# Rework of the key-projection prologue in the cross-attention kernel: context load, scratch aliasing, three-way bf16 key split shared by ScalarE and VectorE, and regrouped score rows in DRAM

A Trainium2 kernel in raw Bass, reviewed for correctness before it was run.

## The reference

~~~python
import numpy as np
import jax
import jax.numpy as jnp
def _softmax(x, axis=-1):
    return jax.nn.softmax(x, axis=axis)
def _gelu(x):
    return jax.nn.gelu(x, approximate=True)
def _silu(x):
    return jax.nn.silu(x)
def _sigmoid(x):
    return jax.nn.sigmoid(x)
def _layernorm(x, axis=-1, eps=1e-05):
    m = jnp.mean(x, axis=axis, keepdims=True)
    v = jnp.var(x, axis=axis, keepdims=True)
    return (x - m) / jnp.sqrt(v + eps)
def _scatter_add(tgt, idx, src, axis=0):
    return tgt.at[idx].add(src)
def _segment_sum(src, seg, n):
    return jax.ops.segment_sum(src, seg, n)
kernel_name = 'mk_xattn_ffn_d1_seqx_r8_d71348'
def setup_inputs(seed: int=0):
    np.random.seed(seed)
    _w = jnp.asarray
    def _rec_inputs():
        import jax
        import jax.numpy as jnp
        _rk = jax.random.key(seed)
        x = -0.0002928 + 1 * jax.random.normal(jax.random.fold_in(_rk, 1), (1, 1024, 128), jnp.float32)
        _lenS = 1024 - jax.random.randint(jax.random.fold_in(_rk, 7), (1,), 0, max(1, 1024 // 4) + 1, jnp.int32)
        _lenS2 = 6404 - jax.random.randint(jax.random.fold_in(_rk, 8), (1,), 0, max(1, 6404 // 4) + 1, jnp.int32)
        _ctx_1024P = jax.random.normal(jax.random.fold_in(_rk, 11), (1, 16, 128), jnp.float32)
        _ctx_1024c = jax.random.dirichlet(jax.random.fold_in(_rk, 511), 0.3 * jnp.ones((16,), jnp.float32), (1, 6404))
        _ctx_1024t = jnp.einsum('bsk,bkd->bsd', _ctx_1024c, _ctx_1024P)
        _ctx_1024t = _ctx_1024t * jax.lax.rsqrt(jnp.mean(jnp.square(_ctx_1024t)) + 1e-12) * 0.953939
        ctx_1024 = -1.39393e-06 + 0.999914 * (_ctx_1024t + 0.3 * jax.random.normal(jax.random.fold_in(_rk, 611), (1, 6404, 128), jnp.float32))
        _validS = jnp.arange(1024)[None, :] < _lenS[:, None]
        _validS2 = jnp.arange(6404)[None, :] < _lenS2[:, None]
        _causal = jnp.tril(jnp.ones((1024, 1024), dtype=bool))
        mask_SxS2_bk1 = jnp.broadcast_to(_validS2[0:1, :], (1024, 6404))
        return (x, ctx_1024, mask_SxS2_bk1)
    x, ctx_1024, mask_SxS2_bk1 = _rec_inputs()
    def _L0_xattn_setup():
        import jax, jax.numpy as jnp
        import numpy as np
        B, S, D, H = (2, 256, 128, 16)
        HW = D // H
        MASK_FILL = -100000000.0
        key0 = jax.random.key(seed)
        ks = jax.random.split(key0, 12)
        inp = {'query': jax.random.normal(ks[0], (B, S, D), jnp.float32), 'key': jax.random.normal(ks[1], (B, S, D), jnp.float32), 'value': jax.random.normal(ks[2], (B, S, D), jnp.float32), 'mask': jax.random.randint(ks[3], (S, S), 0, 2).astype(jnp.bool_), 'Wq': jax.random.normal(ks[4], (H, HW, D), jnp.float32) * 0.02, 'bq': jnp.zeros((H, HW), jnp.float32), 'Wk': jax.random.normal(ks[5], (H, HW, D), jnp.float32) * 0.02, 'bk': jnp.zeros((H, HW), jnp.float32), 'Wv': jax.random.normal(ks[6], (H, HW, D), jnp.float32) * 0.02, 'bv': jnp.zeros((H, HW), jnp.float32), 'Wo': jax.random.normal(ks[7], (D, H, HW), jnp.float32) * 0.02, 'bo': jnp.zeros((D,), jnp.float32)}
        return inp
    _L0_xattn_all = _L0_xattn_setup()
    _L0_xattn_in = {k: v for k, v in _L0_xattn_all.items() if k in ('Wq', 'bq', 'Wk', 'bk', 'Wv', 'bv', 'Wo', 'bo')}
    del _L0_xattn_all
    def _L0_ffn_setup():
        import jax, jax.numpy as jnp
        import numpy as np
        H, I, E_ROUTED, TOP_K = (128, 352, 7, 2)
        B, S = (4, 256)
        def _expert(h, g, u, d):
            return jnp.einsum('...i,hi->...h', jax.nn.silu(h @ g.T) * (h @ u.T), d)
        key = jax.random.key(seed)
        ks = jax.random.split(key, 10)
        sc = 0.02
        return {'x': jax.random.normal(ks[0], (B, S, H), dtype=jnp.float32), 'sg': jax.random.normal(ks[1], (I, H), dtype=jnp.float32) * sc, 'su': jax.random.normal(ks[2], (I, H), dtype=jnp.float32) * sc, 'sd': jax.random.normal(ks[3], (H, I), dtype=jnp.float32) * sc, 'rg': jax.random.normal(ks[4], (E_ROUTED, I, H), dtype=jnp.float32) * sc, 'ru': jax.random.normal(ks[5], (E_ROUTED, I, H), dtype=jnp.float32) * sc, 'rd': jax.random.normal(ks[6], (E_ROUTED, H, I), dtype=jnp.float32) * sc, 'wr': jax.random.normal(ks[7], (E_ROUTED, H), dtype=jnp.float32) * sc, 'rb': jnp.zeros((E_ROUTED,), dtype=jnp.float32)}
    _L0_ffn_all = _L0_ffn_setup()
    _L0_ffn_in = {k: v for k, v in _L0_ffn_all.items() if k in ('sg', 'su', 'sd', 'rg', 'ru', 'rd', 'wr', 'rb')}
    del _L0_ffn_all
    return {'x': x, 'ctx_1024': ctx_1024, 'mask_SxS2_bk1': mask_SxS2_bk1, 'L0_xattn_Wq': _L0_xattn_in['Wq'], 'L0_xattn_bq': _L0_xattn_in['bq'], 'L0_xattn_Wk': _L0_xattn_in['Wk'], 'L0_xattn_bk': _L0_xattn_in['bk'], 'L0_xattn_Wv': _L0_xattn_in['Wv'], 'L0_xattn_bv': _L0_xattn_in['bv'], 'L0_xattn_Wo': _L0_xattn_in['Wo'], 'L0_xattn_bo': _L0_xattn_in['bo'], 'L0_ffn_sg': _L0_ffn_in['sg'], 'L0_ffn_su': _L0_ffn_in['su'], 'L0_ffn_sd': _L0_ffn_in['sd'], 'L0_ffn_rg': _L0_ffn_in['rg'], 'L0_ffn_ru': _L0_ffn_in['ru'], 'L0_ffn_rd': _L0_ffn_in['rd'], 'L0_ffn_wr': _L0_ffn_in['wr'], 'L0_ffn_rb': _L0_ffn_in['rb']}
def reference(x, ctx_1024, mask_SxS2_bk1, L0_xattn_Wq, L0_xattn_bq, L0_xattn_Wk, L0_xattn_bk, L0_xattn_Wv, L0_xattn_bv, L0_xattn_Wo, L0_xattn_bo, L0_ffn_sg, L0_ffn_su, L0_ffn_sd, L0_ffn_rg, L0_ffn_ru, L0_ffn_rd, L0_ffn_wr, L0_ffn_rb):
    import jax
    import jax.numpy as jnp
    def _L0_xattn_ref(query, key, value, mask, Wq, bq, Wk, bk, Wv, bv, Wo, bo):
        import jax, jax.numpy as jnp
        import numpy as np
        B, S, D, H = (2, 256, 128, 16)
        HW = D // H
        MASK_FILL = -100000000.0
        q = jnp.einsum('bsd,hwd->bhsw', query, Wq) + bq[:, None, :]
        k = jnp.einsum('btd,hwd->bhtw', key, Wk) + bk[:, None, :]
        v = jnp.einsum('btd,hwd->bhtw', value, Wv) + bv[:, None, :]
        logits = jnp.einsum('bhsw,bhtw->bhst', q, k)
        logits = jnp.where(mask, MASK_FILL, logits)
        score = jax.nn.softmax(logits, axis=-1)
        attn = jnp.einsum('bhst,bhtw->bhsw', score, v) / jnp.sqrt(jnp.float32(HW))
        out = jnp.einsum('bhsw,ohw->bso', attn, Wo) + bo
        return out
    def _L0_ffn_ref(x, sg, su, sd, rg, ru, rd, wr, rb):
        import jax, jax.numpy as jnp
        import numpy as np
        H, I, E_ROUTED, TOP_K = (128, 352, 7, 2)
        B, S = (4, 256)
        def _expert(h, g, u, d):
            return jnp.einsum('...i,hi->...h', jax.nn.silu(h @ g.T) * (h @ u.T), d)
        shared_out = _expert(x, sg, su, sd)
        logits = x @ wr.T + rb
        probs = jax.nn.softmax(logits, axis=-1)
        scores, idx = jax.lax.top_k(probs, TOP_K)
        scores = scores / scores.sum(axis=-1, keepdims=True)
        w = jnp.sum(scores[..., None] * jax.nn.one_hot(idx, E_ROUTED, dtype=x.dtype), axis=-2)
        out = shared_out
        for e in range(E_ROUTED):
            out = out + w[..., e:e + 1] * _expert(x, rg[e], ru[e], rd[e])
        return out
    x = x + _L0_xattn_ref(_layernorm(x, axis=-1), ctx_1024, ctx_1024, mask_SxS2_bk1, L0_xattn_Wq, L0_xattn_bq, L0_xattn_Wk, L0_xattn_bk, L0_xattn_Wv, L0_xattn_bv, L0_xattn_Wo, L0_xattn_bo)
    x = x + _L0_ffn_ref(_layernorm(x, axis=-1), L0_ffn_sg, L0_ffn_su, L0_ffn_sd, L0_ffn_rg, L0_ffn_ru, L0_ffn_rd, L0_ffn_wr, L0_ffn_rb)
    return x
_drawn_inputs = setup_inputs
def setup_inputs(seed=0):
    import zlib
    import numpy as np
    out = dict(_drawn_inputs(seed))
    spreads = {'L0_xattn_bq': (0.0, 0.8),
     'L0_xattn_bk': (0.0, 0.8),
     'L0_xattn_bv': (0.0, 0.8),
     'L0_xattn_bo': (0.0, 0.1),
     'L0_ffn_rb': (0.0, 0.8)}
    factors = {'ctx_1024': 7.0,
     'L0_xattn_Wq': 8.0,
     'L0_xattn_Wk': 8.0,
     'L0_xattn_Wv': 6.277,
     'L0_xattn_Wo': 4.663,
     'L0_ffn_sg': 5.295,
     'L0_ffn_su': 4.881,
     'L0_ffn_sd': 4.889,
     'L0_ffn_rg': 8.0,
     'L0_ffn_ru': 8.0,
     'L0_ffn_rd': 8.0,
     'L0_ffn_wr': 8.0}
    for name, (base, spread) in spreads.items():
        noise = np.random.default_rng([zlib.crc32(name.encode()), seed]).standard_normal(out[name].shape)
        drawn = base * np.exp(spread * noise) if base else spread * noise
        out[name] = jnp.asarray(drawn.astype(out[name].dtype))
    for name, factor in factors.items():
        out[name] = (out[name] * factor).astype(out[name].dtype)
    return out
~~~

## The kernel before

This version passed the check below.

Parts that the change does not touch are left out, as marked.

~~~python
from contextlib import ExitStack
import concourse.bass as bass
from concourse import mybir
F32 = mybir.dt.float32
BF16 = mybir.dt.bfloat16
I32 = mybir.dt.int32
U8 = mybir.dt.uint8
ALU = mybir.AluOpType
ACT = mybir.ActivationFunctionType
AX = mybir.AxisListType.X
P = 128
KT = 128
BLK = 2 * KT
HW = 8
PARTS = 3
Q_TERM = (0, 1, 2, 0, 1, 0)
K_TERM = (0, 0, 0, 1, 1, 2)
MASK_ROW = len(Q_TERM) * HW
MAX_ROW = MASK_ROW + 1
HALF = 64
BIG = float(2.0 ** 100)
FLOOR = -1.0e9
def padded_keys(T):
    return -(-T // BLK) * BLK
def xattn_moe(nc, x, ctxT, mask, wqT, bq, wkT, bk, wvT, bv, woT, bo, gu, dn, wrT, rb, out, T):
    S, D = x.shape
    QT = S // P
    QC = S // 512
    TP = ctxT.shape[1]
    NB = TP // BLK
    NT = TP // KT
    H = D // HW
    NP = H // 2
    STAGES = NP + 2
    E, _, I2 = gu.shape
    I = I2 // 2
    ER = E - 1
    ICH = [(o, min(P, I - o)) for o in range(0, I, P)]
    NI = len(ICH)
    PIECES = [(t, min(8, NT - t)) for t in range(0, NT, 8)]
    MW = 8 * KT // 4
    assert D == P and QC == 2 and QT == 8 and H == 16 and NI == 3 and E % 2 == 0 and NB % 2 == 0
    k_scr = nc.dram_tensor("k_scr", (H, MAX_ROW, TP), BF16, kind="Internal").ap()
    v_scr = nc.dram_tensor("v_scr", (NT, KT, H * (HW + 1)), F32, kind="Internal").ap()
    q_scr = nc.dram_tensor("q_scr", (PARTS, D, S), BF16, kind="Internal").ap()
    m_scr = nc.dram_tensor("m_scr", (NP, PARTS, 2 * QT, P), BF16, kind="Internal").ap()
    with ExitStack() as ctx:
        def sb(name, shape, dt=F32):
            return ctx.enter_context(nc.sbuf_tensor(name, shape, dt))
        def sem(name):
            return ctx.enter_context(nc.semaphore(name))
        PS = ctx.enter_context(nc.psum_tensor("PS", [P, 8, 512], F32))
        SM = 2
        OB = 6
        x_sb = sb("x_sb", [P, QT, D])
        mask_sb = sb("mask_sb", [P, QT, TP], U8)
        mask_and = sb("mask_and", [P, TP // 4], I32)
        mask_or = sb("mask_or", [P, TP // 4], I32)
        flags_bf = sb("flags_bf", [P, 2, TP], BF16)
        o_sb = flags_bf[:, :, :].rearrange("p a k -> p (a k)")[:, 0:NP * 1024].bitcast(F32) \
            .rearrange("p (s q) -> p s q", s=NP)
        m_ring = mask_and[:, 0:QT * KT].bitcast(BF16).rearrange("p (b t k) -> p b t k", b=2, t=QT)
        acc = mask_or[:, 0:S].bitcast(F32).rearrange("p (t d) -> p t d", t=QT)
        ctx_all = sb("ctx_all", [P, TP])
        tree = [[ctx_all[:, o + n:o + n + w].bitcast(I32) for n, w in ((0, 4 * MW), (4 * MW, 2 * MW))]
                for o in (0, 6 * MW)]
        q_parts = ctx_all[:, 4096:4096 + PARTS * S // 2].bitcast(BF16).rearrange("p (j q) -> p j q", j=PARTS)
        prob = ctx_all[:, 0:4096].rearrange("p (b v q) -> p b v q", b=2, v=2 * QC)
        k_parts = sb("k_parts", [P, PARTS, TP], BF16)
        late = k_parts[:, :, :].rearrange("p j k -> p (j k)").bitcast(F32)
        sizes = (2 * NI * 512, 2 * 512, 2 * I2, 2 * NI * D, 6 * QT * ER, NP * 16, NP * 16)
        ends = [sum(sizes[:n + 1]) for n in range(len(sizes))]
        hid = late[:, 0:ends[0]].rearrange("p (c n q) -> p c n q", c=2, n=NI)
        sg = late[:, ends[0]:ends[1]].rearrange("p (b q) -> p b q", b=2)
        w_gu = late[:, ends[1]:ends[2]].rearrange("p (b i) -> p b i", b=2)
        w_dn = late[:, ends[2]:ends[3]].rearrange("p (b n o) -> p b n o", b=2, n=NI)
        rt = late[:, ends[3]:ends[4]].rearrange("p (n t e) -> p n t e", n=6, t=QT)
        none_l = late[:, ends[4]:ends[5]]
        den = late[:, ends[5]:ends[6]]
        q_st = sb("q_st", [P, NP, S], BF16)
        wq_sb = sb("wq_sb", [P, D])
        wk_sb = sb("wk_sb", [P, D])
# ... lines 83 to 85 left out
        bq_sb = sb("bq_sb", [P, 1])
        bk_sb = sb("bk_sb", [P, 1])
        bv_sb = sb("bv_sb", [P, D])
        bo_sb = sb("bo_sb", [P, D])
# ... lines 90 to 94 left out
        zeros_b = sb("zeros_b", [P, 512], BF16)
        q_rows = sb("q_rows", [1 + PARTS, S], BF16)
        blk_idx = sb("blk_idx", [1, NB], I32)
        blk_idx_f = sb("blk_idx_f", [1, NB])
        e_rank = sb("e_rank", [P, ER], I32)
        e_rank_f = sb("e_rank_f", [P, ER])
        tmp_a = sb("tmp_a", [P, QT, D])
        tmp_b = sb("tmp_b", [P, QT, D])
        xnT = sb("xnT", [P, S])
        st8 = sb("st8", [P, 6, QT])
        flag = sb("flag", [P, 3, NT])
        row = sb("row", [1, 4, 2 * NB])
        ctl = sb("ctl", [1, 3], I32)
        mrow_bf = sb("mrow_bf", [NT, KT], BF16)
        ctx_blk = sb("ctx_blk", [P, BLK])
        k32 = sb("k32", [P, BLK])
        kr1 = sb("kr1", [P, BLK])
        v_blk = sb("v_blk", [P, 2, H, HW + 1])
        csum = sb("csum", [P, 1])
        csum_b = sb("csum_b", [P, P])
        k_ring = sb("k_ring", [P, 2, 2, 2, BLK], BF16)
        v_ring = sb("v_ring", [P, 2, 2 * (HW + 1)])
        tile_max = sb("tile_max", [P, 2, 2 * QT])
        run_max = sb("run_max", [P, 32])
        maxT = sb("maxT", [P, 32])
        max_r = sb("max_r", [P, 32])
        max_p = sb("max_p", [P, PARTS, 32], BF16)
        rs = sb("rs", [P, 6, QT])
        w_all = sb("w_all", [P, E, QT])
        w_cur = sb("w_cur", [P, 2, QT])
        x_in = sem("x_in")
        mask_in = [sem(f"mask_in{n}") for n in range(len(PIECES))]
        mask_tree = sem("mask_tree")
        mask_cast = sem("mask_cast")
        ctx_in = sem("ctx_in")
        ctx_full = sem("ctx_full")
        q_weights = sem("q_weights")
        small_in = sem("small_in")
        consts = sem("consts")
        dve_step = sem("dve_step")
        act_step = sem("act_step")
        pe_step = sem("pe_step")
        csum_done = sem("csum_done")
        q_stored = sem("q_stored")
        q_stacked = sem("q_stacked")
        q_rows_in = sem("q_rows_in")
        mrow_stored = sem("mrow_stored")
        ctl_ready = sem("ctl_ready")
        ctx_copied = sem("ctx_copied")
        k_mm = sem("k_mm")
        v_mm = sem("v_mm")
        k_split = sem("k_split")
        v_evac = sem("v_evac")
        v_stored = sem("v_stored")
        k_stored = sem("k_stored")
        q_zeroed = sem("q_zeroed")
        k_in = sem("k_in")
        v_in = [sem("v_in0"), sem("v_in1")]
        tile_done = sem("tile_done")
        mask_tile = sem("mask_tile")
        sc_ready = sem("sc_ready")
        exp_done = sem("exp_done")
        sm_ready = sem("sm_ready")
        max_done = sem("max_done")
        max_init = sem("max_init")
        max_fold = sem("max_fold")
# ... lines 161 to 172 left out
        N_CONST = 15
        N_SMALL = 8
        def pair_slice(L):
            if L < 2:
                return slice(L, L + 3, 2), None, 0
            if L < NP:
                return slice(L - 2, L + 1, 2), 0, 1
            return slice(L - 4, L - 1, 2), 1, None
        V_XN1 = 8
        V_QPARTS = 13
        V_FLAG = 16
        V_MROW = 17
        V_NORM = 34
        V_ATT = 41
        V_ATT_T = 42
        V_XN2 = 51
        V_XN2_T = 52
        V_GAP = 65
        def block_of(it, first):
            return nc.s_assert_within(it + first, 0, NB - 1, skip_runtime_bounds_check_because="it < NB - first")
        block = ctx.enter_context(nc.Block())
        @block.sync
        def _(sp):
            sp.sem_inc(v_stored, 16)
            sp.dma_start(x_sb[:, :, :], x.rearrange("(t p) d -> p t d", p=P)).then_inc(x_in, 16)
            sp.dma_start(wq_sb[:, :], wqT).then_inc(q_weights, 16)
            sp.dma_start(bq_sb[:, :], bq).then_inc(q_weights, 16)
            for n, (t0, nt) in enumerate(PIECES):
                cols = slice(t0 * KT, (t0 + nt) * KT)
                sp.dma_start(mask_sb[:, :, cols], mask.rearrange("(t p) k -> p t k", p=P)[:, :, cols]) \
                    .then_inc(mask_in[n], 16)
            sp.wait_ge(dve_step, V_QPARTS)
            sp.dma_start(q_scr.rearrange("j r q -> r j q"), q_parts[:, :, :]).then_inc(q_stored, 16)
            sp.wait_ge(q_stored, 16)
            sp.wait_ge(q_zeroed, 2)
            q_src = q_scr.rearrange("j (p h w) q -> j h w p q", h=2, w=HW)
            for h in range(2):
                for t, j in enumerate(Q_TERM):
                    r0 = h * HALF + t * HW
                    sp.dma_start(q_st[r0:r0 + HW, :, :], q_src[j, h]).then_inc(q_stacked, 16)
            sp.wait_ge(dve_step, V_MROW)
            sp.dma_start(k_scr[:, MASK_ROW, :].rearrange("h (t k) -> t h k", k=KT),
                         mrow_bf[:, :].unsqueeze(1).to_broadcast([NT, H, KT])).then_inc(mrow_stored, 16)
            sp.wait_ge(ctl_ready, 1)
            first = sp.value_load(ctl[0:1, 0:1], min_val=0, max_val=NB - 1)
            nblk = sp.value_load(ctl[0:1, 2:3], min_val=1, max_val=NB)
            with sp.Fori(0, nblk) as it:
                cols = bass.ds(block_of(it, first) * BLK, BLK)
                sp.dma_start(ctx_all[:, cols], ctxT[:, cols]).then_inc(ctx_in, 16)
            with sp.Fori(0, nblk) as it:
                blk = block_of(it, first)
                sp.wait_ge(v_evac, it + 2)
                sp.dma_start(v_scr[bass.ds(blk * 2, 2), :, :].rearrange("t k n -> k t n"),
                             v_blk[:, :, :, :].rearrange("p t h w -> p t (h w)")).then_inc(v_stored, 16)
                sp.wait_ge(k_split, it * 5 + (5 + 5))
                for t, j in enumerate(K_TERM):
                    sp.dma_start(k_scr[:, t * HW:(t + 1) * HW, bass.ds(blk * BLK, BLK)],
                                 k_parts[:, j, bass.ds(blk * BLK, BLK)]).then_inc(k_stored, 16)
            v_flat = v_scr.rearrange("t k n -> (t k n)")
            k_src = k_scr.rearrange("(p h) r k -> h r p k", h=2)
            for L in range(STAGES):
                pairs, _, _ = pair_slice(L)
                pairs_n = len(range(NP)[pairs])
                s = max(L - 2, 0)
                with sp.Fori(0, nblk) as it:
                    blk = block_of(it, first)
                    g = sp.snap(it + nblk * L)
                    slot = sp.snap(g & 1)
                    started = sp.snap((g >> 1) * 8 + slot * 4 + 1)
                    t2 = sp.snap((it + nblk * s) * 2)
                    sp.wait_ge(sm_ready, started)
                    for h in range(2):
                        sp.dma_start(k_ring[h * HALF:h * HALF + MAX_ROW, bass.ds(slot, 1), :, h, :]
                                     .rearrange("r a u k -> r (a u) k")[:, 0:pairs_n, :],
                                     k_src[h, :, pairs, bass.ds(blk * BLK, BLK)]).then_inc(k_in, 16)
                    if L >= 2:
                        n0 = s * 2 * (HW + 1)
                        for b in range(2):
                            sp.wait_ge(tile_done, t2 + (b + 1))
                            sp.dma_start(v_ring[:, b, :],
                                         v_scr[bass.ds(blk * 2 + b, 1), :, n0:n0 + 2 * (HW + 1)]
                                         .rearrange("t k n -> k (t n)")).then_inc(v_in[b], 16)
            def load_expert(e, b):
                sp.dma_start(w_gu[:, b, :], gu[bass.ds(e, 1), :, :].rearrange("e d i -> d (e i)")) \
                    .then_inc(w_in[b], 16)
                sp.dma_start(w_dn[:, b, 0:2, :],
                             dn[bass.ds(e, 1), 0:2 * P, :].rearrange("e (c i) o -> i (e c) o", i=P)) \
                    .then_inc(w_in[b], 16)
                sp.dma_start(w_dn[0:ICH[2][1], b, 2, :],
                             dn[bass.ds(e, 1), 2 * P:I, :].rearrange("e i o -> i (e o)")).then_inc(w_in[b], 16)
            load_expert(0, 0)
            load_expert(1, 1)
# ... lines 265 to 274 left out
        def _(pool):
# ... lines 276 to 281 left out
            const(nc.gpsimd.memset(neg_ident[:, :], 0.0))
            pool.wait_ge(consts, 2)
            const(nc.gpsimd.affine_select(out=ident[:, :], in_=ident[:, :], compare_op=ALU.not_equal, fill=1.0,
                                          base=0, pattern=[[-1, P]], channel_multiplier=1))
# ... lines 286 to 291 left out
            const(nc.gpsimd.memset(v_blk[:, :, :, :], 1.0))
            const(nc.gpsimd.iota(blk_idx[:, :], pattern=[[1, NB]], base=-(NB - 1), channel_multiplier=0))
            const(nc.gpsimd.iota(e_rank[:, :], pattern=[[-1, ER]], base=ER, channel_multiplier=0))
            const(nc.gpsimd.memset(k_ring[:, :, :, :, :], 0.0))
            pool.wait_ge(consts, N_CONST - 3)
            const(nc.gpsimd.memset(q_rows[0:1, :], 1.0))
            for h in range(2):
                const(nc.gpsimd.memset(k_ring[h * HALF + 32:(h + 1) * HALF, :, :, h, :], -1.0))
            assert made == N_CONST
            for h in range(2):
                nc.gpsimd.memset(q_st[h * HALF + 32:(h + 1) * HALF, :, :], 0.0).then_inc(q_zeroed, 1)
            pool.wait_ge(consts, N_CONST)
            pool.wait_ge(q_zeroed, 2)
            for h in range(2):
                r0 = h * HALF + MASK_ROW
                pool.dma_start(q_st[r0:r0 + 1 + PARTS, :, :],
                               q_rows[:, :].unsqueeze(1).to_broadcast([1 + PARTS, NP, S])).then_inc(q_rows_in, 16)
            pool.wait_ge(ctl_ready, 1)
            first = pool.value_load(ctl[0:1, 0:1], min_val=0, max_val=NB - 1)
            mixed = pool.value_load(ctl[0:1, 1:2], min_val=0, max_val=1)
            nblk = pool.value_load(ctl[0:1, 2:3], min_val=1, max_val=NB)
            all_in = pool.snap(nblk * 16)
            with pool.Fori(0, nblk) as it:
                blk = block_of(it, first)
                pool.wait_ge(ctx_in, all_in)
                pool.wait_ge(v_mm, it + 1)
                nc.gpsimd.tensor_copy(ctx_blk[:, :], ctx_all[:, bass.ds(blk * BLK, BLK)]).then_inc(ctx_copied, 1)
            pool.wait_ge(k_stored, nblk * (16 * len(K_TERM)))
            pool.wait_ge(v_stored, nblk * 16 + 16)
            pool.wait_ge(mrow_stored, 16)
            pool.sem_inc(sm_ready, 4)
            pool.sem_inc(tile_done, 2)
            for L in range(STAGES):
                with pool.If(mixed > 0):
                    with pool.Fori(0, nblk) as it:
                        blk = block_of(it, first)
                        u4 = pool.snap((it + nblk * L) * 4)
                        for b in range(2):
                            pool.wait_ge(sm_ready, u4 + (2 * b + 2))
                            nc.gpsimd.tensor_copy(m_ring[:, b, :, :],
                                                  mask_sb[:, :, bass.ds(blk * BLK + b * KT, KT)]) \
                                .then_inc(mask_tile, 1)
                if L < NP:
                    pool.wait_ge(max_split, 5 * (L + 1))
                    for b in range(4):
                        pool.dma_start(m_scr[L, :, :, 32 * b:32 * b + 32].rearrange("j c q -> c j q"),
                                       max_p[32 * b:32 * b + 2 * QT, :, :]).then_inc(max_stored, 16)
                    pool.wait_ge(max_stored, 64 * (L + 1))
                    for h in range(2):
                        r0 = h * HALF + MAX_ROW
                        pool.dma_start(q_st[r0:r0 + PARTS, L, :].rearrange("j (t q) -> j t q", t=QT),
                                       m_scr[L, :, h:2 * QT:2, :]) \
                            .then_inc(max_in, 16)
        @block.scalar
        def _(act):
            for dst, src in ((wk_sb[:, :], wkT), (bk_sb[:, :], bk),
                             (wv_sb[:, :], wvT), (wo_sb[:, :], woT), (wr_sb[:, :], wrT),
                             (bv_sb[:, :], bv.to_broadcast([P, D])), (bo_sb[:, :], bo.to_broadcast([P, D])),
                             (rb_sb[:, :], rb.to_broadcast([P, ER]))):
                act.dma_start(dst, src).then_inc(small_in, 16)
            act.sem_inc(exp_done, 4)
            act.sem_inc(v_evac, 1)
            done = 0
            def step(ins):
# ... lines 356 to 358 left out
            def std_dev(v_at):
                act.wait_ge(dve_step, v_at)
                step(nc.scalar.activation(st8[:, 3, :], st8[:, 2, :], ACT.Sqrt))
            std_dev(V_XN1 - 2)
            for c in range(QC):
                act.wait_ge(pe_step, c + 1)
                step(nc.scalar.activation(xnT[:, c * 512:(c + 1) * 512], PS[:, c, :], ACT.Copy))
            for n, (t0, nt) in enumerate(PIECES):
                act.wait_ge(mask_tree, 6 * (n + 1))
                for a, m in enumerate((mask_and, mask_or)):
                    nc.scalar.activation(flags_bf[:, a, t0 * KT:(t0 + nt) * KT],
                                         m[:, t0 * KT // 4:(t0 + nt) * KT // 4].bitcast(U8),
                                         ACT.Copy).then_inc(mask_cast, 1)
            act.wait_ge(ctl_ready, 1)
            nblk = act.value_load(ctl[0:1, 2:3], min_val=1, max_val=NB)
            act.wait_ge(consts, N_CONST)
            with act.Fori(0, nblk) as it:
                act.wait_ge(v_mm, it + 2)
                act.wait_ge(v_stored, it * 16 + 16)
                nc.scalar.activation(v_blk[:, :, :, 0:HW],
                                     PS[:, 1, 0:2 * D].rearrange("p (t h w) -> p t h w", t=2, w=HW),
                                     ACT.Copy).then_inc(v_evac, 1)
            act.wait_ge(ctx_copied, nblk)
            act.wait_ge(max_done, 2 + 1)
            for n in range(NB // 2):
                cols = slice(2 * n * BLK, 2 * (n + 1) * BLK)
                act.dma_start(ctx_all[:, cols], ctxT[:, cols]).then_inc(ctx_full, 16)
                act.wait_ge(ctx_full, 16 * (n + 1))
            nc.scalar.activation(ctx_all[:, :], ctx_all[:, :], ACT.Copy, accum_out=csum[:, :]).then_inc(csum_done, 1)
            act.wait_ge(csum_done, 1)
            for L in range(2, STAGES):
                s = L - 2
                with act.Fori(0, nblk) as it:
                    t2 = act.snap((it + nblk * s) * 2)
                    e8 = act.snap(t2 * 4)
                    for b in range(2):
                        act.wait_ge(tile_done, t2 + (b + 1))
                        for v in range(2 * QC):
                            act.wait_ge(sc_ready, e8 + (4 * b + v + 1))
                            nc.scalar.activation(prob[:, b, v, :], PS[:, v % 2, :],
                                                 ACT.Exp).then_inc(exp_done, 1)
                act.wait_ge(tile_done, nblk * (2 * (s + 1)) + 2)
                nc.scalar.activation(o_sb[:, s, :], PS[:, OB + s % 2, :], ACT.Copy).then_inc(o_evac, 1)
            act.wait_ge(pe_step, 17)
            step(nc.scalar.activation(xnT[:, 0:512], PS[:, 0, :], ACT.Copy))
            std_dev(V_XN2 - 2)
            act.wait_ge(pe_step, 20)
            step(nc.scalar.activation(xnT[:, 0:512], PS[:, 0, :], ACT.Copy))
            act.wait_ge(dve_step, V_GAP)
            step(nc.scalar.activation(rs[:, 3, :], rs[:, 2, :], ACT.Exp))
            assert done == 7, done
            with act.Fori(0, E // 2) as i:
                for b in range(2):
                    for c in range(QC):
                        for ic, (_, n) in enumerate(ICH):
                            k = 6 * b + 3 * c + ic
                            act.wait_ge(gu_ready, i * 12 + (k + 1))
                            nc.scalar.activation(sg[0:n, k % 2, :], PS[0:n, k % 2, :], ACT.Silu) \
                                .then_inc(silu_done, 1)
        @block.tensor
        def _(pe):
# ... lines 420 to 424 left out
            def transpose_tiles(src, c, bank):
                for j in range(4):
                    last = nc.tensor.transpose(PS[:, bank, j * P:(j + 1) * P], src[:, 4 * c + j, :], ident[:, :])
                step(last)
            pe.sem_inc(y_ready, 2)
            pe.sem_inc(v_mm, 1)
            pe.wait_ge(consts, N_CONST)
            pe.wait_ge(dve_step, V_XN1)
# ... lines 433 to 435 left out
            for c in range(QC):
                pe.wait_ge(act_step, 2 + c)
                step(nc.tensor.matmul(PS[:, 2 + c, :], wq_sb[:, :], xnT[:, c * 512:(c + 1) * 512],
                                      start=True, stop=True))
            for n, (t0, nt) in enumerate(PIECES):
                pe.wait_ge(mask_cast, 2 * (n + 1))
                for a in range(2):
# ... lines 443 to 448 left out
            step(nc.tensor.transpose(PS[0:NT, 6, 0:P], flag[:, 0, :], ident[:, :]))
            step(nc.tensor.matmul(PS[0:1, 5, 0:2 * NT], ones_f[:, :], flag[:, 1:3, :].rearrange("p a t -> p (a t)"),
                                  start=True, stop=True))
            pe.wait_ge(small_in, 16 * N_SMALL)
            pe.wait_ge(ctl_ready, 1)
            mixed = pe.value_load(ctl[0:1, 1:2], min_val=0, max_val=1)
            nblk = pe.value_load(ctl[0:1, 2:3], min_val=1, max_val=NB)
            with pe.Fori(0, nblk) as it:
                pe.wait_ge(ctx_copied, it + 1)
                pe.wait_ge(k_split, it * 5 + 1)
                nc.tensor.matmul(PS[:, 0, 0:BLK], wk_sb[:, :], ctx_blk[:, :], start=True, stop=True) \
                    .then_inc(k_mm, 1)
                pe.wait_ge(v_evac, it + 1)
                for t in range(2):
                    last = nc.tensor.matmul(PS[:, 1, t * D:(t + 1) * D], ctx_blk[:, t * KT:(t + 1) * KT],
                                            wv_sb[:, :], start=True, stop=True)
                last.then_inc(v_mm, 1)
            pe.wait_ge(k_split, nblk * 5 + 5)
            pe.wait_ge(v_evac, nblk + 1)
            pe.wait_ge(q_stacked, 16 * 2 * len(Q_TERM))
            pe.wait_ge(q_rows_in, 32)
            def attention_blocks(L, masked):
                _, exp_at, max_at = pair_slice(L)
                s = L - 2
                def chunk_scores(k_at, e8, b, c):
                    for h in range(2):
                        pe.wait_ge(exp_done, e8 + (4 * b + 2 * c + h + 1 + 2))
                        last = nc.tensor.matmul(PS[:, h, :], k_tile(k_at, b, exp_at)[:, h, :],
                                                q_st[:, s, c * 512:(c + 1) * 512],
                                                start=True, stop=not masked)
                        if masked:
# ... lines 480 to 484 left out
                def max_scores(k_at, u4, b, tiles):
                    for t in tiles:
                        u, j = divmod(t, 4)
                        if j == 0:
                            pe.wait_ge(max_done, u4 + (2 * b + u + 1))
                        scores = PS[:, SM + 2 * u + j // 2, j % 2 * BLK:(j % 2 + 1) * BLK]
                        last = nc.tensor.matmul(scores.rearrange("p (h k) -> p h k", h=2),
                                                q_st[:, L, t * P:(t + 1) * P], k_tile(k_at, b, max_at),
                                                start=True, stop=not masked)
                        if masked:
# ... lines 495 to 616 left out
        def _(dve):
# ... lines 618 to 624 left out
            def per_tile(v):
                return v.unsqueeze(2).to_broadcast([P, QT, D])
            def mark(value):
                assert done == value, (done, value)
            def layernorm(src, root):
                step(nc.vector.tensor_reduce(st8[:, 0, :], src[:, :, :], AX, ALU.add))
                step(nc.vector.tensor_scalar(st8[:, 1, :], st8[:, 0, :], -1.0 / D, None, ALU.mult))
                step(nc.vector.tensor_tensor(tmp_b[:, :, :], src[:, :, :], per_tile(st8[:, 1, :]), ALU.add))
                step(nc.vector.tensor_tensor(tmp_a[:, :, :], tmp_b[:, :, :], tmp_b[:, :, :], ALU.mult))
                step(nc.vector.tensor_reduce(st8[:, 0, :], tmp_a[:, :, :], AX, ALU.add))
                step(nc.vector.tensor_scalar(st8[:, 2, :], st8[:, 0, :], 1.0 / D, 1e-5, ALU.mult, ALU.add))
                dve.wait_ge(act_step, root)
                step(nc.vector.reciprocal(st8[:, 4, :], st8[:, 3, :]))
                step(nc.vector.tensor_tensor(tmp_b[:, :, :], tmp_b[:, :, :], per_tile(st8[:, 4, :]), ALU.mult))
            dve.sem_inc(k_split, 5)
            dve.wait_ge(x_in, 16)
            layernorm(x_sb, 1)
            mark(V_XN1)
            def mask_piece(n):
                t0, nt = PIECES[n]
                w0, w = t0 * KT // 4, nt * KT // 4
                pairs = ((mask_and, tree[0], ALU.bitwise_and), (mask_or, tree[1], ALU.bitwise_or))
                dve.wait_ge(mask_in[n], 16)
                words = mask_sb[:, :, t0 * KT:(t0 + nt) * KT].bitcast(I32)
                for m, (four, _), op in pairs:
                    four = four.rearrange("p (t w) -> p t w", t=4)[:, :, 0:w]
                    nc.vector.tensor_tensor(four, words[:, 0:4, :], words[:, 4:8, :], op).then_inc(mask_tree, 1)
                for a, (m, (four, two), op) in enumerate(pairs):
                    dve.wait_ge(mask_tree, 6 * n + 1 + a)
                    four = four.rearrange("p (t w) -> p t w", t=4)[:, :, 0:w]
                    two = two.rearrange("p (t w) -> p t w", t=2)[:, :, 0:w]
                    nc.vector.tensor_tensor(two, four[:, 0:2, :], four[:, 2:4, :], op).then_inc(mask_tree, 1)
                for a, (m, (_, two), op) in enumerate(pairs):
                    dve.wait_ge(mask_tree, 6 * n + 3 + a)
                    two = two.rearrange("p (t w) -> p t w", t=2)[:, :, 0:w]
# ... lines 660 to 665 left out
            rest = tmp_a[:, :, :].rearrange("p t d -> p (t d)")
            step(nc.vector.tensor_scalar(q32, PS[:, 2:4, :].rearrange("p c q -> p (c q)"), bq_sb[:, :], None, ALU.add))
            step(nc.vector.tensor_copy(q_parts[:, 0, :], q32))
            step(nc.vector.tensor_tensor(rest, q32, q_parts[:, 0, :], ALU.subtract))
            step(nc.vector.tensor_copy(q_parts[:, 1, :], rest))
# ... lines 671 to 674 left out
            dve.wait_ge(pe_step, 5)
            step(nc.vector.tensor_scalar(flag[:, 0, :], PS[:, 4, 0:NT], P - 0.5, None, ALU.is_ge))
            step(nc.vector.tensor_scalar(flag[:, 1, :], flag[:, 0, :], -1.0, 1.0, ALU.mult, ALU.add))
            step(nc.vector.scalar_tensor_tensor(flag[:, 2, :], PS[:, 4, NT:2 * NT], 0.5, flag[:, 0, :],
                                                ALU.is_ge, ALU.subtract))
            mark(V_FLAG)
            dve.wait_ge(pe_step, 7)
            step(nc.vector.tensor_scalar(mrow_bf[:, :], PS[0:NT, 6, 0:KT], -BIG, None, ALU.mult))
            mark(V_MROW)
            dve.wait_ge(consts, N_CONST)
            step(nc.vector.tensor_reduce(row[:, 0, :], PS[0:1, 5, 0:2 * NT].rearrange("p (n t) -> p n t", t=2),
                                         AX, ALU.max))
            step(nc.vector.tensor_copy(blk_idx_f[:, :], blk_idx[:, :]))
            step(nc.vector.scalar_tensor_tensor(row[:, 1, 0:NB], row[:, 0, 0:NB], 0.5, blk_idx_f[:, :],
                                                ALU.is_ge, ALU.mult))
            step(nc.vector.tensor_reduce(row[:, 2, 0:1], row[:, 1, 0:NB], AX, ALU.min))
            step(nc.vector.tensor_scalar(ctl[:, 0:1], row[:, 2, 0:1], float(NB - 1), None, ALU.add))
            step(nc.vector.tensor_reduce(row[:, 3, 0:1], row[:, 0, NB:2 * NB], AX, ALU.max))
            step(nc.vector.tensor_scalar(ctl[:, 2:3], row[:, 2, 0:1], -1.0, 1.0, ALU.mult, ALU.add))
            nc.vector.tensor_scalar(ctl[:, 1:2], row[:, 3, 0:1], 0.5, None, ALU.is_ge).then_inc(ctl_ready, 1)
            dve.wait_ge(mask_cast, 2 * len(PIECES))
            dve.wait_ge(small_in, 16 * N_SMALL)
            step(nc.vector.tensor_tensor(acc[:, :, :], x_sb[:, :, :],
                                         bo_sb[:, :].unsqueeze(1).to_broadcast([P, QT, D]), ALU.add))
            step(nc.vector.tensor_copy(e_rank_f[:, :], e_rank[:, :]))
            dve.wait_ge(small_in, 16 * N_SMALL)
            dve.wait_ge(ctl_ready, 1)
            first = dve.value_load(ctl[0:1, 0:1], min_val=0, max_val=NB - 1)
            nblk = dve.value_load(ctl[0:1, 2:3], min_val=1, max_val=NB)
            with dve.Fori(0, nblk) as it:
                blk = block_of(it, first)
                it5 = dve.snap(it * 5 + 5)
                cols = bass.ds(blk * BLK, BLK)
                dve.wait_ge(k_mm, it + 1)
                nc.vector.tensor_scalar(k32[:, :], PS[:, 0, 0:BLK], bk_sb[:, :], None, ALU.add).then_inc(k_split, 1)
                dve.wait_ge(k_split, it5 + 1)
                nc.vector.tensor_copy(k_parts[:, 0, cols], k32[:, :]).then_inc(k_split, 1)
                dve.wait_ge(k_split, it5 + 2)
                nc.vector.tensor_tensor(kr1[:, :], k32[:, :], k_parts[:, 0, cols], ALU.subtract).then_inc(k_split, 1)
                dve.wait_ge(k_split, it5 + 3)
                nc.vector.tensor_copy(k_parts[:, 1, cols], kr1[:, :]).then_inc(k_split, 1)
                dve.wait_ge(k_split, it5 + 4)
                nc.vector.tensor_tensor(k_parts[:, 2, cols], kr1[:, :], k_parts[:, 1, cols], ALU.subtract) \
                    .then_inc(k_split, 1)
            nc.vector.memset(maxT[:, :], 0.0).then_inc(max_init, 1)
            nc.vector.memset(run_max[:, :], FLOOR).then_inc(max_init, 1)
            dve.sem_inc(max_done, 2)
            dve.sem_inc(max_fold, 2)
            for L in range(NP):
                if L:
                    nc.vector.memset(run_max[:, 0:2 * QT], FLOOR).then_inc(max_init, 1)
                dve.wait_ge(max_init, 2 + L)
                with dve.Fori(0, nblk) as it:
                    g = dve.snap(it + nblk * L)
                    u4 = dve.snap(g * 4)
                    dve.wait_ge(max_fold, g * 2 + 2)
                    for b in range(2):
                        for u in range(2):
                            dve.wait_ge(sm_ready, u4 + (2 * b + u + 1 + 4))
                            nc.vector.tensor_reduce(tile_max[:, b, QT * u:QT * (u + 1)],
                                                    PS[:, SM + 2 * u:SM + 2 * u + 2, :]
                                                    .rearrange("p n (m k) -> p (n m) k", k=KT),
                                                    AX, ALU.max).then_inc(max_done, 1)
                    dve.wait_ge(max_done, u4 + 4 + 2)
                    nc.vector.tensor_tensor(tile_max[:, 0, :], tile_max[:, 0, :], tile_max[:, 1, :], ALU.max) \
                        .then_inc(max_fold, 1)
# ... lines 741 to 749 left out
                dve.wait_ge(max_split, 5 * L + 2)
                nc.vector.tensor_tensor(max_r[:, :], maxT[:, :], max_p[:, 0, :], ALU.subtract).then_inc(max_split, 1)
                dve.wait_ge(max_split, 5 * L + 3)
                nc.vector.tensor_copy(max_p[:, 1, :], max_r[:, :]).then_inc(max_split, 1)
# ... lines 754 to 828 left out
            with dve.Fori(0, E // 2) as i:
                dve.wait_ge(y_used, i * 4 + 2)
                nc.vector.tensor_copy(w_cur[:, :, :], w_all[:, bass.ds(i * 2, 2), :]).then_inc(w_copied, 1)
                def hidden(b, c):
                    dve.wait_ge(y_ready, i * 4 + (2 * b + c + 1))
# ... lines 834 to 856 left out
def kernel(**inputs):
# ... lines 858 to 863 left out
    S, D = x.shape
    T = a["ctx_1024"].shape[1]
    front = padded_keys(T) - T
    I = a[ff + "sg"].shape[0]
# ... lines 868 to 883 left out
    args = {n: nc.dram_tensor(f"in_{n}", v.shape, mybir.dt.from_np(v.dtype), kind="ExternalInput").ap()
            for n, v in arrays.items()}
    out = nc.dram_tensor("out", (1, S, D), F32, kind="ExternalOutput").ap()
# ... lines 887 to 890 left out
~~~

## The change

The change shortens the prologue that projects keys and values and splits the keys into three bf16 parts. The context is loaded once by a single early DMA, because the mask tree and the query parts now borrow the still unused `k_parts` storage instead of `ctx_all`. ScalarE writes the first bf16 key part straight from PSUM with the bias, and VectorE forms the residual with one `scalar_tensor_tensor`, so `k32` and two VectorE operations per block go away. Score rows are regrouped by key part so that three broadcast stores replace six stores per block.

~~~diff
--- before.py
+++ after.py
@@ -12,11 +12,10 @@
 KT = 128
 BLK = 2 * KT
 HW = 8
 PARTS = 3
-Q_TERM = (0, 1, 2, 0, 1, 0)
-K_TERM = (0, 0, 0, 1, 1, 2)
-MASK_ROW = len(Q_TERM) * HW
+K_ROW = (0, 3 * HW, 5 * HW)
+MASK_ROW = 6 * HW
 MAX_ROW = MASK_ROW + 1
 HALF = 64
 BIG = float(2.0 ** 100)
 FLOOR = -1.0e9
@@ -61,14 +60,14 @@
             .rearrange("p (s q) -> p s q", s=NP)
         m_ring = mask_and[:, 0:QT * KT].bitcast(BF16).rearrange("p (b t k) -> p b t k", b=2, t=QT)
         acc = mask_or[:, 0:S].bitcast(F32).rearrange("p (t d) -> p t d", t=QT)
         ctx_all = sb("ctx_all", [P, TP])
-        tree = [[ctx_all[:, o + n:o + n + w].bitcast(I32) for n, w in ((0, 4 * MW), (4 * MW, 2 * MW))]
-                for o in (0, 6 * MW)]
-        q_parts = ctx_all[:, 4096:4096 + PARTS * S // 2].bitcast(BF16).rearrange("p (j q) -> p j q", j=PARTS)
         prob = ctx_all[:, 0:4096].rearrange("p (b v q) -> p b v q", b=2, v=2 * QC)
         k_parts = sb("k_parts", [P, PARTS, TP], BF16)
         late = k_parts[:, :, :].rearrange("p j k -> p (j k)").bitcast(F32)
+        tree = [[late[:, o + n:o + n + w].bitcast(I32) for n, w in ((0, 4 * MW), (4 * MW, 2 * MW))]
+                for o in (0, 6 * MW)]
+        q_parts = late[:, 4096:4096 + PARTS * S // 2].bitcast(BF16).rearrange("p (j q) -> p j q", j=PARTS)
         sizes = (2 * NI * 512, 2 * 512, 2 * I2, 2 * NI * D, 6 * QT * ER, NP * 16, NP * 16)
         ends = [sum(sizes[:n + 1]) for n in range(len(sizes))]
         hid = late[:, 0:ends[0]].rearrange("p (c n q) -> p c n q", c=2, n=NI)
         sg = late[:, ends[0]:ends[1]].rearrange("p (b q) -> p b q", b=2)
@@ -106,9 +105,8 @@
         row = sb("row", [1, 4, 2 * NB])
         ctl = sb("ctl", [1, 3], I32)
         mrow_bf = sb("mrow_bf", [NT, KT], BF16)
         ctx_blk = sb("ctx_blk", [P, BLK])
-        k32 = sb("k32", [P, BLK])
         kr1 = sb("kr1", [P, BLK])
         v_blk = sb("v_blk", [P, 2, H, HW + 1])
         csum = sb("csum", [P, 1])
         csum_b = sb("csum_b", [P, P])
@@ -126,9 +124,8 @@
         mask_in = [sem(f"mask_in{n}") for n in range(len(PIECES))]
         mask_tree = sem("mask_tree")
         mask_cast = sem("mask_cast")
         ctx_in = sem("ctx_in")
-        ctx_full = sem("ctx_full")
         q_weights = sem("q_weights")
         small_in = sem("small_in")
         consts = sem("consts")
         dve_step = sem("dve_step")
@@ -142,8 +139,9 @@
         ctl_ready = sem("ctl_ready")
         ctx_copied = sem("ctx_copied")
         k_mm = sem("k_mm")
         v_mm = sem("v_mm")
+        k_part0 = sem("k_part0")
         k_split = sem("k_split")
         v_evac = sem("v_evac")
         v_stored = sem("v_stored")
         k_stored = sem("k_stored")
@@ -200,35 +198,37 @@
             for n, (t0, nt) in enumerate(PIECES):
                 cols = slice(t0 * KT, (t0 + nt) * KT)
                 sp.dma_start(mask_sb[:, :, cols], mask.rearrange("(t p) k -> p t k", p=P)[:, :, cols]) \
                     .then_inc(mask_in[n], 16)
+            sp.dma_start(ctx_all[:, :], ctxT).then_inc(ctx_in, 16)
             sp.wait_ge(dve_step, V_QPARTS)
             sp.dma_start(q_scr.rearrange("j r q -> r j q"), q_parts[:, :, :]).then_inc(q_stored, 16)
             sp.wait_ge(q_stored, 16)
             sp.wait_ge(q_zeroed, 2)
             q_src = q_scr.rearrange("j (p h w) q -> j h w p q", h=2, w=HW)
             for h in range(2):
-                for t, j in enumerate(Q_TERM):
-                    r0 = h * HALF + t * HW
-                    sp.dma_start(q_st[r0:r0 + HW, :, :], q_src[j, h]).then_inc(q_stacked, 16)
+                for j in range(PARTS):
+                    n = PARTS - j
+                    for i in range(n):
+                        r0 = h * HALF + K_ROW[j] + i
+                        sp.dma_start(q_st[r0:r0 + (HW - 1) * n + 1:n, :, :], q_src[i, h]).then_inc(q_stacked, 16)
             sp.wait_ge(dve_step, V_MROW)
             sp.dma_start(k_scr[:, MASK_ROW, :].rearrange("h (t k) -> t h k", k=KT),
                          mrow_bf[:, :].unsqueeze(1).to_broadcast([NT, H, KT])).then_inc(mrow_stored, 16)
             sp.wait_ge(ctl_ready, 1)
             first = sp.value_load(ctl[0:1, 0:1], min_val=0, max_val=NB - 1)
             nblk = sp.value_load(ctl[0:1, 2:3], min_val=1, max_val=NB)
             with sp.Fori(0, nblk) as it:
-                cols = bass.ds(block_of(it, first) * BLK, BLK)
-                sp.dma_start(ctx_all[:, cols], ctxT[:, cols]).then_inc(ctx_in, 16)
-            with sp.Fori(0, nblk) as it:
                 blk = block_of(it, first)
                 sp.wait_ge(v_evac, it + 2)
                 sp.dma_start(v_scr[bass.ds(blk * 2, 2), :, :].rearrange("t k n -> k t n"),
                              v_blk[:, :, :, :].rearrange("p t h w -> p t (h w)")).then_inc(v_stored, 16)
-                sp.wait_ge(k_split, it * 5 + (5 + 5))
-                for t, j in enumerate(K_TERM):
-                    sp.dma_start(k_scr[:, t * HW:(t + 1) * HW, bass.ds(blk * BLK, BLK)],
-                                 k_parts[:, j, bass.ds(blk * BLK, BLK)]).then_inc(k_stored, 16)
+                sp.wait_ge(k_split, it * 3 + (3 + 3))
+                cols = bass.ds(blk * BLK, BLK)
+                for j in range(PARTS):
+                    n = PARTS - j
+                    sp.dma_start(k_scr[:, K_ROW[j]:K_ROW[j] + HW * n, cols].rearrange("h (w i) k -> h w i k", w=HW),
+                                 k_parts[:, j, cols].unsqueeze(1).to_broadcast([P, n, BLK])).then_inc(k_stored, 16)
             v_flat = v_scr.rearrange("t k n -> (t k n)")
             k_src = k_scr.rearrange("(p h) r k -> h r p k", h=2)
             for L in range(STAGES):
                 pairs, _, _ = pair_slice(L)
@@ -309,15 +309,14 @@
             pool.wait_ge(ctl_ready, 1)
             first = pool.value_load(ctl[0:1, 0:1], min_val=0, max_val=NB - 1)
             mixed = pool.value_load(ctl[0:1, 1:2], min_val=0, max_val=1)
             nblk = pool.value_load(ctl[0:1, 2:3], min_val=1, max_val=NB)
-            all_in = pool.snap(nblk * 16)
             with pool.Fori(0, nblk) as it:
                 blk = block_of(it, first)
-                pool.wait_ge(ctx_in, all_in)
+                pool.wait_ge(ctx_in, 16)
                 pool.wait_ge(v_mm, it + 1)
                 nc.gpsimd.tensor_copy(ctx_blk[:, :], ctx_all[:, bass.ds(blk * BLK, BLK)]).then_inc(ctx_copied, 1)
-            pool.wait_ge(k_stored, nblk * (16 * len(K_TERM)))
+            pool.wait_ge(k_stored, nblk * (16 * PARTS))
             pool.wait_ge(v_stored, nblk * 16 + 16)
             pool.wait_ge(mrow_stored, 16)
             pool.sem_inc(sm_ready, 4)
             pool.sem_inc(tile_done, 2)
@@ -369,22 +368,23 @@
                     nc.scalar.activation(flags_bf[:, a, t0 * KT:(t0 + nt) * KT],
                                          m[:, t0 * KT // 4:(t0 + nt) * KT // 4].bitcast(U8),
                                          ACT.Copy).then_inc(mask_cast, 1)
             act.wait_ge(ctl_ready, 1)
+            first = act.value_load(ctl[0:1, 0:1], min_val=0, max_val=NB - 1)
             nblk = act.value_load(ctl[0:1, 2:3], min_val=1, max_val=NB)
             act.wait_ge(consts, N_CONST)
+            act.wait_ge(q_stored, 16)
             with act.Fori(0, nblk) as it:
+                blk = block_of(it, first)
+                act.wait_ge(k_mm, it + 1)
+                nc.scalar.activation(k_parts[:, 0, bass.ds(blk * BLK, BLK)], PS[:, 0, 0:BLK], ACT.Identity,
+                                     bias=bk_sb[:, :]).then_inc(k_part0, 1)
                 act.wait_ge(v_mm, it + 2)
                 act.wait_ge(v_stored, it * 16 + 16)
                 nc.scalar.activation(v_blk[:, :, :, 0:HW],
                                      PS[:, 1, 0:2 * D].rearrange("p (t h w) -> p t h w", t=2, w=HW),
                                      ACT.Copy).then_inc(v_evac, 1)
             act.wait_ge(ctx_copied, nblk)
-            act.wait_ge(max_done, 2 + 1)
-            for n in range(NB // 2):
-                cols = slice(2 * n * BLK, 2 * (n + 1) * BLK)
-                act.dma_start(ctx_all[:, cols], ctxT[:, cols]).then_inc(ctx_full, 16)
-                act.wait_ge(ctx_full, 16 * (n + 1))
             nc.scalar.activation(ctx_all[:, :], ctx_all[:, :], ACT.Copy, accum_out=csum[:, :]).then_inc(csum_done, 1)
             act.wait_ge(csum_done, 1)
             for L in range(2, STAGES):
                 s = L - 2
@@ -454,19 +454,19 @@
             mixed = pe.value_load(ctl[0:1, 1:2], min_val=0, max_val=1)
             nblk = pe.value_load(ctl[0:1, 2:3], min_val=1, max_val=NB)
             with pe.Fori(0, nblk) as it:
                 pe.wait_ge(ctx_copied, it + 1)
-                pe.wait_ge(k_split, it * 5 + 1)
+                pe.wait_ge(k_split, it * 3 + 1)
                 nc.tensor.matmul(PS[:, 0, 0:BLK], wk_sb[:, :], ctx_blk[:, :], start=True, stop=True) \
                     .then_inc(k_mm, 1)
                 pe.wait_ge(v_evac, it + 1)
                 for t in range(2):
                     last = nc.tensor.matmul(PS[:, 1, t * D:(t + 1) * D], ctx_blk[:, t * KT:(t + 1) * KT],
                                             wv_sb[:, :], start=True, stop=True)
                 last.then_inc(v_mm, 1)
-            pe.wait_ge(k_split, nblk * 5 + 5)
+            pe.wait_ge(k_split, nblk * 3 + 3)
             pe.wait_ge(v_evac, nblk + 1)
-            pe.wait_ge(q_stacked, 16 * 2 * len(Q_TERM))
+            pe.wait_ge(q_stacked, 16 * 2 * 6)
             pe.wait_ge(q_rows_in, 32)
             def attention_blocks(L, masked):
                 _, exp_at, max_at = pair_slice(L)
                 s = L - 2
@@ -635,9 +635,9 @@
                 step(nc.vector.tensor_scalar(st8[:, 2, :], st8[:, 0, :], 1.0 / D, 1e-5, ALU.mult, ALU.add))
                 dve.wait_ge(act_step, root)
                 step(nc.vector.reciprocal(st8[:, 4, :], st8[:, 3, :]))
                 step(nc.vector.tensor_tensor(tmp_b[:, :, :], tmp_b[:, :, :], per_tile(st8[:, 4, :]), ALU.mult))
-            dve.sem_inc(k_split, 5)
+            dve.sem_inc(k_split, 3)
             dve.wait_ge(x_in, 16)
             layernorm(x_sb, 1)
             mark(V_XN1)
             def mask_piece(n):
@@ -698,23 +698,21 @@
                                          bo_sb[:, :].unsqueeze(1).to_broadcast([P, QT, D]), ALU.add))
             step(nc.vector.tensor_copy(e_rank_f[:, :], e_rank[:, :]))
             dve.wait_ge(small_in, 16 * N_SMALL)
             dve.wait_ge(ctl_ready, 1)
+            dve.wait_ge(q_stored, 16)
             first = dve.value_load(ctl[0:1, 0:1], min_val=0, max_val=NB - 1)
             nblk = dve.value_load(ctl[0:1, 2:3], min_val=1, max_val=NB)
             with dve.Fori(0, nblk) as it:
                 blk = block_of(it, first)
-                it5 = dve.snap(it * 5 + 5)
+                it3 = dve.snap(it * 3 + 3)
                 cols = bass.ds(blk * BLK, BLK)
-                dve.wait_ge(k_mm, it + 1)
-                nc.vector.tensor_scalar(k32[:, :], PS[:, 0, 0:BLK], bk_sb[:, :], None, ALU.add).then_inc(k_split, 1)
-                dve.wait_ge(k_split, it5 + 1)
-                nc.vector.tensor_copy(k_parts[:, 0, cols], k32[:, :]).then_inc(k_split, 1)
-                dve.wait_ge(k_split, it5 + 2)
-                nc.vector.tensor_tensor(kr1[:, :], k32[:, :], k_parts[:, 0, cols], ALU.subtract).then_inc(k_split, 1)
-                dve.wait_ge(k_split, it5 + 3)
+                dve.wait_ge(k_part0, it + 1)
+                nc.vector.scalar_tensor_tensor(kr1[:, :], PS[:, 0, 0:BLK], bk_sb[:, :], k_parts[:, 0, cols],
+                                               ALU.add, ALU.subtract).then_inc(k_split, 1)
+                dve.wait_ge(k_split, it3 + 1)
                 nc.vector.tensor_copy(k_parts[:, 1, cols], kr1[:, :]).then_inc(k_split, 1)
-                dve.wait_ge(k_split, it5 + 4)
+                dve.wait_ge(k_split, it3 + 2)
                 nc.vector.tensor_tensor(k_parts[:, 2, cols], kr1[:, :], k_parts[:, 1, cols], ALU.subtract) \
                     .then_inc(k_split, 1)
             nc.vector.memset(maxT[:, :], 0.0).then_inc(max_init, 1)
             nc.vector.memset(run_max[:, :], FLOOR).then_inc(max_init, 1)
~~~

## The check

The check is the build for the chip, then a run in the instruction-level simulator with its race detector on. The run must end, and the outputs must be finite and agree with the reference within bounds. The ways it can end:

A. it passes
B. a data race: two accesses to the same memory (SBUF, PSUM or DRAM) that nothing orders, a PSUM bank conflict among them
C. a semaphore race: a wait that different increments can meet, or an increment or clear that is not ordered with a wait and can change what the wait sees
D. deadlock or hang: instructions wait on each other for ever, whether the build finds the cycle, the simulator stops, or the run times out
E. NaN or inf turns up in an output or on the way
F. wrong values: finite, but they differ from the reference by more than the check allows
G. a read of memory that was never written or still holds another tile's data, or an access out of bounds
H. the build refuses the kernel: no space, an operand or instruction that the hardware rules do not allow, or a check of the builder such as low-precision accumulation
I. the chip stops the program with an error

## The review, before the run

**Aliasing.** `late` has 9984 fp32 words. The tree takes 0..3072, inside key part 0 (words 0..3328). `q_parts` takes 4096..5632, inside part 1.
- ScalarE writes part 0. It has already waited `mask_tree, 6 * (n + 1)` for every piece, so all tree reads are over.
- VectorE writes parts 1 and 2 after `dve.wait_ge(q_stored, 16)`, so the query store has finished reading. Safe.

**`ctx_all`.** One DMA raises `ctx_in` to 16 and Pool waits for it. The in-place checksum on ScalarE waits `ctx_copied, nblk`, and `csum_done` orders the later `prob` writes. Nothing else overwrites the context now, so dropping the reload and the `max_done` wait is sound.

**PSUM bank 0.** PE writes, ScalarE reads after `k_mm`, and VectorE reads after `k_part0`, so the two readers never overlap. PE's next write waits `k_split, it * 3 + 1`. With the initial 3, that count means the previous trip's residual has finished reading. Bank 1 keeps its `v_mm`/`v_evac` pair.

**Counts.**
- `k_split` starts at 3 and gains 3 per trip. SP waits 3·it+6 and PE finally waits 3·nblk+3.
- `k_stored` gains 48 per trip.
- `q_stacked` sees 2·(3+2+1) DMAs of 16.
- `bk_sb` reaches ScalarE through PE's `small_in` wait and `k_mm`.
- No wait cycle appears.

**Layout.** Row `K_ROW[j] + w*n + i` holds query part i and key part j. The groups have 24, 16 and 8 rows, ending at `MASK_ROW` 48. They give the same six products as before, and both sides use the same order.

**Numerics.** ScalarE and VectorE each form PSUM plus bias in fp32 with one rounding, so the residual matches the old one. The operation has only one PSUM input.

**DMA forms.** `q_st[...:n, :, :]` steps partitions in dim 0, which a DMA can address. The three stores to interleaved rows touch disjoint bytes. The key store pairs `[128, n, 256]` with `[16, 8, n, 256]`. The old store already paired `[128, 256]` with `[16, 8, 256]`, but the new one has an extra broadcast dimension, so a builder limit on dimensions is a small risk.

**`kr1` across trips: least trusted.** There is one `kr1` buffer. The last operation of a trip reads it: `tensor_tensor(k_parts[:, 2, cols], kr1, ...)`, which brings `k_split` to 3·it+6. The first operation of the next trip overwrites it, behind only `dve.wait_ge(k_part0, it + 1)`.

With trip 0 followed by trip 1:
- VectorE's own last wait in trip 0 is `k_split >= 5`, which covers the part-1 copy but not the part-2 subtract that makes 6.
- In trip 1 it waits `k_part0 >= 2`. That comes from ScalarE after `k_mm >= 2`, which comes from PE after `k_split >= 4`. Four means only that trip 0's residual was written.
- ScalarE's `v_stored` wait reaches no further than an older trip.

So no semaphore path joins the subtract's read of `kr1` to the next write of `kr1`; only VectorE queue order remains. The old code was covered. `kr1` was written third, after `k_split, it5 + 2`, a count that includes the whole previous trip. Moving the residual to the front of the trip lost that cover.

The rest of the kernel does not lean on queue order for this hazard. `dve.wait_ge(max_fold, g * 2 + 2)` appears to exist only so that `tile_max` is not rewritten while the previous fold reads it. The `y_used` wait ahead of the `w_cur` copy looks like the same guard. The Bass rules also say same-engine waits are often required.

A wait on `k_split >= it3` before the residual, or a second `kr1` buffer, would close it. If the detector accepts queue order for a write after a read on one engine, the version passes, because VectorE streams in order and the values should be right.

Chances: A 34%, B 48%, C 2%, D 2%, E 1%, F 3%, G 1%, H 8%, I 1%.

Forecast: B

## The result

The version failed with a data race.

~~~text
RaceCondition: Single-core race (core 0)
WRITE(kr1) without proper synchronization with prior op READ(kr1) which is DVE instruction #72, but this WRITE is only synchronized with DVE instructions through #71.
Prior Instruction I-7896 : DVE TensorTensor out=[dt.bfloat16@k_parts_set:R[DVE_tmp_7901][[19968, 128], [1, 256]]] in=[dt.float32@kr1_set:[[256, 128], [1, 256]], dt.bfloat16@k_parts_set:R[DVE_tmp_7891][[19968, 128], [1, 256]]] op=AluOpType.subtract  update:S[k_split]++1
Current Instruction I-7872 : DVE TensorScalarPtr out=[dt.float32@kr1_set:[[256, 128], [1, 256]]] in=[dt.float32@PS_set:[[4096, 128], [1, 256]], dt.float32@bk_sb_set:[[1, 128], [1, 1]], dt.bfloat16@k_parts_set:R[DVE_tmp_7879][[19968, 128], [1, 256]]] op0=AluOpType.add reverse0=False op1=AluOpType.subtract reverse1=False apply_transpose=False is_tensor_scalar_addr=False is_scalar_tensor_tensor=True is_tensor_tensor_scan=False negate_second_output=False  update:S[k_split]++1
~~~

## The repair

A later version passed the same check. Against the failing version:

~~~diff
--- before.py
+++ after.py
@@ -701,18 +701,19 @@
             dve.wait_ge(ctl_ready, 1)
             dve.wait_ge(q_stored, 16)
             first = dve.value_load(ctl[0:1, 0:1], min_val=0, max_val=NB - 1)
             nblk = dve.value_load(ctl[0:1, 2:3], min_val=1, max_val=NB)
             with dve.Fori(0, nblk) as it:
                 blk = block_of(it, first)
                 it3 = dve.snap(it * 3 + 3)
                 cols = bass.ds(blk * BLK, BLK)
                 dve.wait_ge(k_part0, it + 1)
+                dve.wait_ge(k_split, it3)
                 nc.vector.scalar_tensor_tensor(kr1[:, :], PS[:, 0, 0:BLK], bk_sb[:, :], k_parts[:, 0, cols],
                                                ALU.add, ALU.subtract).then_inc(k_split, 1)
                 dve.wait_ge(k_split, it3 + 1)
                 nc.vector.tensor_copy(k_parts[:, 1, cols], kr1[:, :]).then_inc(k_split, 1)
                 dve.wait_ge(k_split, it3 + 2)
                 nc.vector.tensor_tensor(k_parts[:, 2, cols], kr1[:, :], k_parts[:, 1, cols], ALU.subtract) \
                     .then_inc(k_split, 1)
             nc.vector.memset(maxT[:, :], 0.0).then_inc(max_init, 1)
             nc.vector.memset(run_max[:, :], FLOOR).then_inc(max_init, 1)
~~~

## Why

The fault is a write after read on `kr1` between consecutive trips of VectorE's key-split loop. There is one `kr1` buffer for all trips. The last instruction of a trip reads it:

`nc.vector.tensor_tensor(k_parts[:, 2, cols], kr1[:, :], k_parts[:, 1, cols], ALU.subtract)`

The first instruction of the next trip overwrites it, behind a single wait:

`dve.wait_ge(k_part0, it + 1)`

Count `k_split`. `dve.sem_inc(k_split, 3)` starts it at 3. In trip `it` the residual brings it to 3·it+4, the part-1 copy to 3·it+5 and the part-2 subtract to 3·it+6. VectorE's own waits in that trip are `it3 + 1` = 3·it+4 and `it3 + 2` = 3·it+5. So VectorE has waited for the copy, but nothing in the trip waits for the subtract.

The way round through the other engines reaches less far. In trip `it+1`, `k_part0` comes from ScalarE after `k_mm`, and PE raises `k_mm` after `pe.wait_ge(k_split, it * 3 + 1)`. For trip `it+1` that value is 3·it+4, which means only that trip `it`'s residual is complete. ScalarE's preceding `v_stored` wait leads back only to an older trip. The greatest count known when `kr1` is rewritten is therefore 3·it+5, one short of the subtract.

This is what the message says. The prior operation is the subtract reading `kr1`, "DVE instruction #72". The current write "is only synchronized with DVE instructions through #71", which by the count above is the part-1 copy. The first trip's write has no earlier read of `kr1`, so the reported write belongs to a later trip. The message does not say which.

The earlier version was ordered by its arrangement. It wrote `kr1` as the third operation, after `dve.wait_ge(k_split, it5 + 2)`, and that count includes all five increments of the trip before. Its first operation wrote `k32`, whose last reader was covered by `dve.wait_ge(k_split, it5 + 3)` in the same trip. Removing `k32` put the `kr1` write at the head of the trip and lost that cover.

The repair is one line, `dve.wait_ge(k_split, it3)`, before the residual. `it3` is 3·it+3, the value that the previous trip's subtract produces. In the first trip it is 3, which `dve.sem_inc(k_split, 3)` has already supplied, so it does not block. Only VectorE raises `k_split` in the code printed, so no other engine's increment can fill the count. This is a real cure: the wait orders the write after completion of the read it conflicts with. The repair adds no buffer and switches nothing off.

Nothing else differs in the repair as printed, and that version passed. The DMA regrouping, the `late` aliasing, the single context load and the ScalarE key part are therefore not part of this failure, and the check accepts them. A second `kr1` buffer might also serve, but that was not run. The evidence does not show whether any value was wrong in the failing version, since the message reports ordering and not data.

## On a chip

Harm on a chip is not shown. The Trainium skill's VectorE page says that the drain between Vector operations is not a data-visibility fence, but its measurements of unsynchronised neighbours on one engine are reads after writes, while this is a write after a read. Since VectorE's queue is strictly in order, the values may well come out right, but that is an inference and not a measurement, and the same page adds that a next operation which is not held starts before the pipe has emptied.

## The review in hindsight

The review was right in both the letter and the place. The deciding step was to follow every semaphore path that reaches the new first operation of the trip and take the greatest count each one proves: "`k_split >= 5`, which covers the part-1 copy but not the part-2 subtract that makes 6", and 4 through PE and ScalarE. The tool's "#72" and "#71" show the same gap of one instruction.

Comparing with the old position of the `kr1` write also helped, because it showed that the order had once been carried by `it5 + 2`. The first fix it named, a wait on `k_split >= it3`, is the repair that passed.

It left 34% on passing because it could not tell whether the detector accepts queue order for a write after a read on one engine. The result answers that: queue order alone was not enough here.

## What to carry to other kernels

When operations are removed or fused in a loop that reuses one scratch buffer, find the new first writer and the last reader of the previous trip, and check that some wait reaches that reader's increment. A wait inside a trip can silently cover the trip before, and moving the write ahead of it drops that cover. The race detector demanded this for two instructions on VectorE, so queue order should not be counted as the ordering there. For a round trip through other engines, check which count the waits along it require; here it was the one raised by the residual, two short of the subtract.
